# A change to a kernel

A Trainium2 kernel in Tile for eight cores. Each change is traced through the code before it is run; then its result is given, and at the end why.

## The inputs

From the reference program:

~~~python
kernel_name = 'mk_prb_d1_jaxref_r8_d83dfd'
_drawn_inputs = setup_float32
def setup_float32(seed: int=0):
    np.random.seed(seed)
    _w = jnp.asarray
    def _L0_attn_setup():
        import jax, jax.numpy as jnp
        import numpy as np
        H = 32
        G = 8
        D = 128
        HID = 512
        THETA = 10000.0
        def _rope(x, pos):
            half = D // 2
            inv_freq = 1.0 / THETA ** (jnp.arange(0, half, dtype=jnp.float32) / half)
            ang = pos[:, None].astype(jnp.float32) * inv_freq[None, :]
            cos = jnp.cos(ang)[None, None]
            sin = jnp.sin(ang)[None, None]
            x1, x2 = (x[..., :half], x[..., half:])
            return jnp.concatenate([x1 * cos - x2 * sin, x1 * sin + x2 * cos], axis=-1)
        key = jax.random.key(0)
        ks = jax.random.split(key, 9)
        s = 0.02
        return {'hidden_states': jax.random.normal(ks[0], (1, 256, HID), jnp.float32), 'Wq': jax.random.normal(ks[1], (HID, H * D), jnp.float32) * s, 'bq': jnp.zeros((H * D,), jnp.float32), 'Wk': jax.random.normal(ks[2], (HID, G * D), jnp.float32) * s, 'bk': jnp.zeros((G * D,), jnp.float32), 'Wv': jax.random.normal(ks[3], (HID, G * D), jnp.float32) * s, 'bv': jnp.zeros((G * D,), jnp.float32), 'Wo': jax.random.normal(ks[4], (H * D, HID), jnp.float32) * s, 'bo': jnp.zeros((HID,), jnp.float32)}
    _L0_attn_in = _L0_attn_setup()
    def _L0_ffn_setup():
        import jax, jax.numpy as jnp
        import numpy as np
        ALPHA = 32
        R = 16
        SCALING = ALPHA / R
        key = jax.random.key(0)
        k1, k2, k3, k4 = jax.random.split(key, 4)
        B_, S, D = (4, 256, 512)
        H, r, O = (8, R, 512)
        x = jax.random.normal(k1, (B_, S, D), dtype=jnp.float32)
        A = jax.random.normal(k2, (H, r, D), dtype=jnp.float32) * 0.02
        Bm = jax.random.normal(k3, (H, O, r), dtype=jnp.float32) * 0.02
        Wr = jax.random.normal(k4, (H, D), dtype=jnp.float32) * 0.02
        br = jnp.zeros((H,), dtype=jnp.float32)
        return {'x': x, 'A': A, 'B': Bm, 'Wr': Wr, 'br': br}
    _L0_ffn_in = _L0_ffn_setup()
    _d = {'L0_attn_hidden_states': _L0_attn_in['hidden_states'], 'L0_attn_Wq': _L0_attn_in['Wq'], 'L0_attn_bq': _L0_attn_in['bq'], 'L0_attn_Wk': _L0_attn_in['Wk'], 'L0_attn_bk': _L0_attn_in['bk'], 'L0_attn_Wv': _L0_attn_in['Wv'], 'L0_attn_bv': _L0_attn_in['bv'], 'L0_attn_Wo': _L0_attn_in['Wo'], 'L0_attn_bo': _L0_attn_in['bo'], 'L0_ffn_A': _L0_ffn_in['A'], 'L0_ffn_B': _L0_ffn_in['B'], 'L0_ffn_Wr': _L0_ffn_in['Wr'], 'L0_ffn_br': _L0_ffn_in['br']}
    _x0 = _d['L0_attn_hidden_states']
    _d['L0_attn_hidden_states'] = jax.random.normal(jax.random.fold_in(jax.random.key(0), 1), (1, 1024, 512), dtype=_x0.dtype)
    del _x0
    return _d
def setup_float32(seed=0):
    import zlib
    import numpy as np
    out = dict(_drawn_inputs(seed))
    spreads = {'L0_attn_bq': (0.0, 0.8),
     'L0_attn_bk': (0.0, 0.8),
     'L0_attn_bv': (0.0, 0.1),
     'L0_attn_bo': (0.0, 0.1),
     'L0_ffn_br': (0.0, 0.1)}
    factors = {'L0_attn_Wq': 6.127, 'L0_attn_Wk': 5.973}
    for name, (base, spread) in spreads.items():
        noise = np.random.default_rng([zlib.crc32(name.encode()), seed]).standard_normal(out[name].shape)
        drawn = base * np.exp(spread * noise) if base else spread * noise
        out[name] = jnp.asarray(drawn.astype(out[name].dtype))
    for name, factor in factors.items():
        out[name] = (out[name] * factor).astype(out[name].dtype)
    return out
def setup_inputs():
    return {k: jnp.asarray(v).astype(jnp.bfloat16) for k, v in setup_float32(0).items()}
~~~

## The kernel

This version passes the check below.

~~~python
import numpy as np
import ml_dtypes
from concourse import mybir, bass
F32 = mybir.dt.float32
BF = mybir.dt.bfloat16
ACT = mybir.ActivationFunctionType
ALU = mybir.AluOpType
AX = mybir.AxisListType
ALL = ("core_a", "core_b", "hbm")
GROUPS = [list(range(8))]
S = 1024
HID = 512
D = 128
H = 4
KT = HID // 128
NT = S // 128
EPS = 1e-5
def input_shard_spec():
    return {
        "L0_attn_Wq": (None, ALL),
        "L0_attn_bq": (ALL,),
        "L0_attn_Wk": (None, ALL),
        "L0_attn_bk": (ALL,),
        "L0_attn_Wv": (None, ALL),
        "L0_attn_bv": (ALL,),
        "L0_attn_Wo": (ALL, None),
    }
def _tables():
    half = D // 2
    inv = (1.0 / 10000.0 ** (np.arange(half, dtype=np.float32) / half)).astype(np.float32)
    ang = inv[:, None] * np.arange(S, dtype=np.float32)[None, :]
    c, s = np.cos(ang), np.sin(ang)
    cos = np.concatenate([c, c], 0)
    sin = np.concatenate([s, -s], 0)
    return cos.astype(ml_dtypes.bfloat16), sin.astype(ml_dtypes.bfloat16)
def _consts():
    ident = np.eye(128, dtype=np.float32)
    sel = np.zeros((128, 240), np.float32)
    for q in range(128):
        sel[q, 112 + q % 16] = 1.0
    return np.concatenate([ident, sel], 1).astype(ml_dtypes.bfloat16)
def kernel(tc, ins, outs):
    nc = tc.nc
    x = ins["L0_attn_hidden_states"]
    out = outs[0]
    cos_np, sin_np = _tables()
    cos_d = nc.inline_tensor(cos_np, name="rope_cos")
    sin_d = nc.inline_tensor(sin_np, name="rope_sin")
    const_d = nc.inline_tensor(_consts(), name="pe_consts")
    pid = nc.sync.partition_id()
    with (
        tc.sbuf_pool(name="w", bufs=1) as wp,
        tc.sbuf_pool(name="st", bufs=2) as sp,
        tc.sbuf_pool(name="pp", bufs=18) as pp,
        tc.psum_pool(name="ps", bufs=3) as ps,
        tc.psum_pool(name="pm", bufs=2) as pm,
        tc.psum_pool(name="pc", bufs=1) as pc,
        tc.psum_pool(name="pa", bufs=1) as pa,
    ):
        cst = wp.tile([128, 368], BF, name="cst")
        ident = cst[:, 0:128]
        wk = wp.tile([128, KT, D], BF, name="wk")
        wv = wp.tile([128, KT, D], BF, name="wv")
        wq = wp.tile([128, KT, H * D], BF, name="wq")
        wo = wp.tile([128, H, HID], BF, name="wo")
        cos = wp.tile([128, S], BF, name="cos")
        sin = wp.tile([128, S], BF, name="sin")
        braw = wp.tile([8, D], BF, name="braw")
        bvb = wp.tile([128, D], BF, name="bvb")
        x01 = wp.tile([128, 2, HID], BF, name="x01")
        x23 = wp.tile([128, 2, HID], BF, name="x23")
        x45 = wp.tile([128, 2, HID], BF, name="x45")
        x67 = wp.tile([128, 2, HID], BF, name="x67")
        xp = [x01, x23, x45, x67]
        xv2 = x[0].rearrange("(c t p) f -> c p t f", t=2, p=128)
        nc.sync.dma_start(out=x01[:, 0], in_=xv2[0, :, 0])
        nc.scalar.dma_start(out=cst[:], in_=const_d[:, :])
        nc.sync.dma_start(out=x01[:, 1], in_=xv2[0, :, 1])
        nc.scalar.dma_start(out=wk[:], in_=ins["L0_attn_Wk"][:, :].rearrange("(k p) n -> p k n", p=128))
        nc.sync.dma_start(out=x23[:], in_=xv2[1])
        nc.scalar.dma_start(out=wq[:], in_=ins["L0_attn_Wq"][:, :].rearrange("(k p) n -> p k n", p=128))
        nc.sync.dma_start(out=braw[0:4, :], in_=ins["L0_attn_bq"][:].rearrange("(h d) -> h d", d=D))
        nc.sync.dma_start(out=braw[4:5, :], in_=ins["L0_attn_bk"][:].rearrange("(h d) -> h d", d=D))
        nc.sync.dma_start(out=cos[:], in_=cos_d[:, :])
        nc.sync.dma_start(out=sin[:], in_=sin_d[:, :])
        nc.sync.dma_start(out=wv[:], in_=ins["L0_attn_Wv"][:, :].rearrange("(k p) n -> p k n", p=128))
        nc.sync.dma_start(out=x45[:], in_=xv2[2])
        nc.sync.dma_start(out=bvb[:], in_=ins["L0_attn_bv"][:].partition_broadcast(128))
        nc.sync.dma_start(out=x67[:], in_=xv2[3])
        nc.sync.dma_start(out=wo[:], in_=ins["L0_attn_Wo"][:, :].rearrange("(h p) n -> p h n", p=128))
        xo = wp.tile([128, HID], BF, name="xo")
        xv = x[0].rearrange("(i r p) f -> i r p f", i=NT, r=8)
        for i in range(NT):
            nc.sync.dma_start(out=xo[i * 16:(i + 1) * 16, :], in_=xv[i, bass.ds(pid, 1), :, :].rearrange("o p f -> (o p) f"))
        a_raw = wp.tile([128, HID], BF, name="a_raw")
        nc.sync.dma_start(out=a_raw[:], in_=ins["L0_ffn_A"][:, :, :].rearrange("h r d -> (h r) d"))
        wr_raw = wp.tile([8, HID], BF, name="wr_raw")
        nc.sync.dma_start(out=wr_raw[:], in_=ins["L0_ffn_Wr"][:, :])
        b_raw = wp.tile([128, KT, 8, 16], BF, name="b_raw")
        for k in range(KT):
            nc.sync.dma_start(out=b_raw[:, k], in_=ins["L0_ffn_B"][:, k * 128:(k + 1) * 128, :].rearrange("h o r -> o h r"))
        bob = wp.tile([128, HID], BF, name="bob")
        nc.sync.dma_start(out=bob[:], in_=ins["L0_attn_bo"][:].partition_broadcast(128))
        brb = wp.tile([128, 8], BF, name="brb")
        nc.sync.dma_start(out=brb[:], in_=ins["L0_ffn_br"][:].partition_broadcast(128))
        epsc = wp.tile([128, 1], F32, name="epsc")
        nc.gpsimd.memset(epsc[:], EPS)
        v1 = wp.tile([128, NT, D + 1], BF, name="v1")
        nc.gpsimd.memset(v1[:, :, D:D + 1], 1.0)
        bt = pm.tile([128, 8], BF, name="bt", tag="m")
        nc.tensor.transpose(bt[:, 0:5], braw[0:5, :], ident[0:5, 0:5])
        bcol = wp.tile([128, 8], F32, name="bcol")
        nc.vector.tensor_copy(bcol[:, 0:5], bt[:, 0:5])
        xnT = [wp.tile([128, KT, 256], BF, name=f"xnT{c}") for c in range(4)]
        qkT = [wp.tile([128, H + 1, 256], BF, name=f"qkT{c}") for c in range(4)]
        def layer_norm(t, eng):
            st = sp.tile([128, 6], F32, name="bst", tag="bst")
            nc.vector.bn_stats(st[:], t)
            mv = sp.tile([128, 2], F32, name="mv", tag="mv")
            nc.vector.bn_aggr(mv[:], st[:])
            rs = sp.tile([128, 1], F32, name="rs", tag="rs")
            nc.scalar.activation(rs[:], mv[:, 1:2], ACT.Ln, bias=epsc[:])
            rs2 = sp.tile([128, 1], F32, name="rs2", tag="rs2")
            nc.scalar.activation(rs2[:], rs[:], ACT.Exp, scale=-0.5)
            xn = sp.tile([128, HID], BF, name="xn", tag="xn", bufs=4)
            eng.tensor_scalar(xn[:], t, mv[:, 0:1], rs2[:], op0=ALU.subtract, op1=ALU.mult)
            return xn
        def transpose_to(dst, xn):
            tp = pm.tile([128, KT, 128], BF, name="tp", tag="m")
            for k in range(KT):
                nc.tensor.transpose(tp[:, k, :], xn[:, k * 128:(k + 1) * 128], ident)
            nc.vector.tensor_copy(dst, tp[:])
        def qkv(c):
            hs = slice(c * 256, c * 256 + 256)
            for a in range(2):
                xn = layer_norm(xp[c][:, a, :], nc.vector if c < 2 else nc.gpsimd)
                transpose_to(xnT[c][:, :, a * 128:(a + 1) * 128], xn)
            qb = sp.tile([128, H + 1, 256], BF, name="qb", tag="qb")
            for g in ((4, 0), (1, 2), (3,)):
                q = ps.tile([128, 2, 256], F32, name="q", tag="s")
                for n, u in enumerate(g):
                    w = wk if u == 4 else wq[:, :, u * D:(u + 1) * D]
                    for k in range(KT):
                        nc.tensor.matmul(q[:, n, :], lhsT=w[:, k, :], rhs=xnT[c][:, k, :], start=k == 0, stop=k == KT - 1)
                    nc.scalar.activation(qb[:, u, :], q[:, n, :], ACT.Identity, bias=bcol[:, u:u + 1])
            ra = sp.tile([128, H + 1, 256], BF, name="ra", tag="ra")
            rb = sp.tile([128, H + 1, 256], BF, name="rb", tag="rb")
            cb = lambda t, lo, hi: t[lo:hi, hs].unsqueeze(1).to_broadcast([hi - lo, H + 1, 256])
            nc.vector.tensor_tensor(ra[:], qb[:], cb(cos, 0, 128), op=ALU.mult)
            nc.vector.tensor_tensor(rb[0:64], qb[64:128], cb(sin, 64, 128), op=ALU.mult)
            nc.vector.tensor_tensor(rb[64:128], qb[0:64], cb(sin, 0, 64), op=ALU.mult)
            nc.vector.tensor_tensor(qkT[c][:], ra[:], rb[:], op=ALU.add)
            for a in range(2):
                t = 2 * c + a
                vp = pm.tile([128, D], F32, name="vp", tag="m")
                for k in range(KT):
                    nc.tensor.matmul(vp[:], lhsT=xnT[c][:, k, a * 128:(a + 1) * 128], rhs=wv[:, k, :], start=k == 0, stop=k == KT - 1)
                nc.vector.tensor_tensor(v1[:, t, 0:D], vp[:], bvb[:], op=ALU.add)
        scale = 1.0 / float(np.sqrt(D))
        probs = {}
        def scores(i):
            order = [i] + list(range(i))
            for j in order:
                s = ps.tile([128, 512], F32, name="s", tag="s")
                nc.tensor.matmul(s[:], lhsT=qkT[j // 2][:, 4, (j % 2) * 128:(j % 2) * 128 + 128], rhs=qkT[i // 2][:, 0:4, (i % 2) * 128:(i % 2) * 128 + 128], start=True, stop=True)
                p = pp.tile([128, H, 128], BF, name="p", tag="p")
                nc.scalar.activation(p[:].rearrange("p h q -> p (h q)"), s[:], ACT.Exp, scale=scale)
                if j == i:
                    nc.gpsimd.affine_select(out=p[:], in_=p[:], pattern=[[0, H], [1, 128]], base=0, channel_multiplier=-1, compare_op=ALU.is_ge, fill=0.0)
                probs[i, j] = p
        def context(i):
            order = list(range(i)) + [i]
            c = pc.tile([128, 2, 512], F32, name="c", tag="c")
            for h in range(H):
                o = c[:, h // 2, (h % 2) * 129:(h % 2) * 129 + 129]
                for n, j in enumerate(order):
                    nc.tensor.matmul(o, lhsT=probs[i, j][:, h, :], rhs=v1[:, j, :], start=n == 0, stop=n == i)
            cv = c[:, :, 0:258].rearrange("p b (h e) -> p b h e", e=129)
            r = sp.tile([128, 2, 2], F32, name="r", tag="r")
            nc.vector.reciprocal(r[:], cv[:, :, :, 128])
            cn = sp.tile([128, 2, 2, 128], BF, name="cn", tag="cn")
            nc.vector.tensor_tensor(cn[:], cv[:, :, :, 0:128], r[:].unsqueeze(3).to_broadcast([128, 2, 2, 128]), op=ALU.mult)
            tp = pm.tile([128, H, 128], BF, name="ctp", tag="m")
            for h in range(H):
                nc.tensor.transpose(tp[:, h, :], cn[:, h // 2, h % 2, :], ident)
            ct = sp.tile([128, H, 128], BF, name="ct", tag="ct")
            nc.vector.tensor_copy(ct[:], tp[:])
            op = pm.tile([128, HID], F32, name="op", tag="m")
            for h in range(H):
                nc.tensor.matmul(op[:], lhsT=ct[:, h, :], rhs=wo[:, h, :], start=h == 0, stop=h == H - 1)
            part = sp.tile([128, HID], BF, name="part", tag="part", bufs=3)
            nc.scalar.activation(part[:], op[:], ACT.Copy)
            return part
        def ffn():
            xn = layer_norm(xo[:], nc.vector)
            xoT = wp.tile([128, KT, 128], BF, name="xoT")
            transpose_to(xoT[:], xn)
            aT = wp.tile([128, KT, 128], BF, name="aT")
            transpose_to(aT[:], a_raw)
            wt = pm.tile([128, KT, 8], BF, name="wt", tag="m")
            for k in range(KT):
                nc.tensor.transpose(wt[:, k, :], wr_raw[:, k * 128:(k + 1) * 128], ident[0:8, 0:8])
            wrT = wp.tile([128, KT, 8], BF, name="wrT")
            nc.vector.tensor_copy(wrT[:], wt[:])
            bt2 = pm.tile([128, KT, 128], BF, name="bt2", tag="m")
            for k in range(KT):
                nc.tensor.transpose(bt2[:, k, :], b_raw[:, k].rearrange("p h r -> p (h r)"), ident)
            bT = wp.tile([128, HID], BF, name="bT")
            nc.vector.tensor_copy(bT[:], bt2[:].rearrange("p k o -> p (k o)"))
            lo = pm.tile([128, 256], F32, name="lo", tag="m")
            for k in range(KT):
                nc.tensor.matmul(lo[:, 0:128], lhsT=xoT[:, k, :], rhs=aT[:, k, :], start=k == 0, stop=k == KT - 1)
            for k in range(KT):
                nc.tensor.matmul(lo[:, 128:136], lhsT=xoT[:, k, :], rhs=wrT[:, k, :], start=k == 0, stop=k == KT - 1)
            lg = sp.tile([128, 8], F32, name="lg", tag="lg")
            nc.vector.tensor_tensor(lg[:], lo[:, 128:136], brb[:], op=ALU.add)
            mx = sp.tile([128, 1], F32, name="mx", tag="mx")
            nc.vector.tensor_reduce(mx[:], lg[:], AX.X, ALU.max, negate=True)
            ex = sp.tile([128, 8], F32, name="ex", tag="ex")
            sm = sp.tile([128, 1], F32, name="sm", tag="sm")
            nc.scalar.activation(ex[:], lg[:], ACT.Exp, bias=mx[:], accum_out=sm[:])
            rc = sp.tile([128, 1], F32, name="rc", tag="rc")
            nc.vector.reciprocal(rc[:], sm[:])
            sc = sp.tile([128, 8], F32, name="sc", tag="sc")
            nc.vector.tensor_scalar(sc[:], ex[:], rc[:], 16.0, op0=ALU.mult, op1=ALU.mult)
            ls = sp.tile([128, 8, 16], BF, name="ls", tag="ls")
            nc.vector.tensor_tensor(ls[:], lo[:, 0:128].rearrange("p (h r) -> p h r", h=8), sc[:].unsqueeze(2).to_broadcast([128, 8, 16]), op=ALU.mult)
            lt = pm.tile([128, 128], BF, name="lt", tag="m")
            nc.tensor.transpose(lt[:], ls[:].rearrange("p h r -> p (h r)"), ident)
            lsT = wp.tile([128, 128], BF, name="lsT")
            nc.vector.tensor_copy(lsT[:], lt[:])
            xb = wp.tile([128, HID], F32, name="xb")
            nc.gpsimd.tensor_tensor(xb[:], xo[:], bob[:], op=ALU.add)
            return lsT, bT, xb
        recvs = [wp.tile([128, HID], BF, name=f"recv{i}") for i in range(NT)]
        ev0 = wp.tile([96, 8, HID], BF, name="ev0")
        ev1 = wp.tile([32, 8, HID], BF, name="ev1")
        acc = pa.tile([128, HID], F32, name="acc", tag="a")
        slot = [0, 0, 1, 1, 2, 3, 4, 5]
        ov = out[0].rearrange("(i r p) f -> i p r f", i=NT, r=8)
        with tc.collective(replica_groups=GROUPS, shared_outs=[r[:] for r in recvs] + [ev0[:], ev1[:]], sems=8) as cc:
            pend = {}
            def send(i, part):
                inc = cc.remote_dma_broadcast_einops(recvs[i][:], part[:], remote_sem=cc.sems[slot[i]], rearrange="R (S p) f -> S (R p) f")
                pend.setdefault(slot[i], []).append((i, inc))
                if i == NT - 1 or slot[i + 1] != slot[i]:
                    got = pend[slot[i]]
                    cc.wait_inc(cc.sems[slot[i]], sum(g[1] for g in got), acquire=[recvs[g[0]][:] for g in got])
            def reduce(i):
                nc.tensor.matmul(acc[:], lhsT=cst[:, 240 - 16 * i:368 - 16 * i], rhs=recvs[i][:], start=False, stop=i in (5, NT - 1), skip_group_check=i > 5)
            def gather(lo, hi, dst, sem, name):
                o = wp.tile([128, HID], BF, name=name)
                nc.vector.tensor_tensor(o[lo:hi], acc[lo:hi], xb[lo:hi], op=ALU.add)
                inc = cc.remote_dma_broadcast_einops(dst[:], o[lo:hi], remote_sem=sem, repeat="R p f -> S p R f")
                cc.wait_inc(sem, inc, acquire=[dst[:]])
                for i in range(lo // 16, hi // 16):
                    a = i * 16 - lo
                    (nc.sync if i % 2 else nc.scalar).dma_start(out=ov[i], in_=dst[a:a + 16])
            qkv(0)
            qkv(1)
            scores(0)
            scores(1)
            parts = {}
            for i in range(NT):
                if i == 0:
                    qkv(2)
                if i == 2:
                    qkv(3)
                if i == 3:
                    lsT, bT, xb = ffn()
                    nc.tensor.matmul(acc[:], lhsT=lsT[:], rhs=bT[:], start=True, stop=False)
                if i >= 1 and i + 1 < NT:
                    scores(i + 1)
                part = context(i)
                send(i, part)
                if i >= 4:
                    reduce(i - 4)
            reduce(4)
            reduce(5)
            gather(0, 96, ev0, cc.sems[6], "o0")
            reduce(6)
            reduce(7)
            gather(96, 128, ev1, cc.sems[7], "o1")
~~~

## The check

Each version is built for the chip and then run in the instruction-level simulator with its race detector on. The run must end, and the outputs must be finite and agree with the reference within bounds. A version can fail by a data race, a semaphore race, a deadlock, NaN or inf, wrong values, a read of memory that it has not written, or a refusal by the build. The simulator fills memory that was never written with NaN and refuses most reads of bytes that still belong to an earlier tile. Tile gives a tile its slot at its first write; tiles of one tag take their slots in the order in which the code first writes them, while other ready work may be reordered; a deadlock over slots is found when the kernel is built.

## Change 1, to the kernel above

~~~diff
--- before.py
+++ after.py
@@ -57,6 +57,16 @@
         tc.psum_pool(name="pc", bufs=1) as pc,
         tc.psum_pool(name="pa", bufs=1) as pa,
     ):
+        warm = wp.tile([128, HID], BF, name="warm")
+        nc.gpsimd.memset(warm[:], 0.0)
+        epsc = wp.tile([128, 2], F32, name="epsc")
+        nc.gpsimd.memset(epsc[:, 0:1], EPS)
+        nc.gpsimd.memset(epsc[:, 1:2], -0.5)
+        v1 = wp.tile([128, NT, D + 1], BF, name="v1")
+        nc.gpsimd.memset(v1[:, :, D:D + 1], 1.0)
+        wps = ps.tile([128, HID], F32, name="wps", tag="s")
+        for _ in range(8):
+            nc.tensor.matmul(wps[:], lhsT=warm[:, 0:128], rhs=warm[:], start=True, stop=True)
         cst = wp.tile([128, 368], BF, name="cst")
         ident = cst[:, 0:128]
         wk = wp.tile([128, KT, D], BF, name="wk")
@@ -66,32 +76,28 @@
         cos = wp.tile([128, S], BF, name="cos")
         sin = wp.tile([128, S], BF, name="sin")
         braw = wp.tile([8, D], BF, name="braw")
-        bvb = wp.tile([128, D], BF, name="bvb")
-        x01 = wp.tile([128, 2, HID], BF, name="x01")
-        x23 = wp.tile([128, 2, HID], BF, name="x23")
-        x45 = wp.tile([128, 2, HID], BF, name="x45")
-        x67 = wp.tile([128, 2, HID], BF, name="x67")
-        xp = [x01, x23, x45, x67]
+        xp = [wp.tile([128, 2, HID], BF, name=f"x{c}") for c in range(4)]
         xv2 = x[0].rearrange("(c t p) f -> c p t f", t=2, p=128)
-        nc.sync.dma_start(out=x01[:, 0], in_=xv2[0, :, 0])
+        nc.sync.dma_start(out=xp[0][:, 0], in_=xv2[0, :, 0])
         nc.scalar.dma_start(out=cst[:], in_=const_d[:, :])
-        nc.sync.dma_start(out=x01[:, 1], in_=xv2[0, :, 1])
+        nc.sync.dma_start(out=xp[0][:, 1], in_=xv2[0, :, 1])
         nc.scalar.dma_start(out=wk[:], in_=ins["L0_attn_Wk"][:, :].rearrange("(k p) n -> p k n", p=128))
-        nc.sync.dma_start(out=x23[:], in_=xv2[1])
+        nc.sync.dma_start(out=braw[0:4, :], in_=ins["L0_attn_bq"][:].rearrange("(h d) -> h d", d=D))
         nc.scalar.dma_start(out=wq[:], in_=ins["L0_attn_Wq"][:, :].rearrange("(k p) n -> p k n", p=128))
-        nc.sync.dma_start(out=braw[0:4, :], in_=ins["L0_attn_bq"][:].rearrange("(h d) -> h d", d=D))
         nc.sync.dma_start(out=braw[4:5, :], in_=ins["L0_attn_bk"][:].rearrange("(h d) -> h d", d=D))
-        nc.sync.dma_start(out=cos[:], in_=cos_d[:, :])
-        nc.sync.dma_start(out=sin[:], in_=sin_d[:, :])
+        nc.sync.dma_start(out=braw[5:6, :], in_=ins["L0_attn_bv"][:].rearrange("(h d) -> h d", d=D))
+        nc.sync.dma_start(out=xp[1][:], in_=xv2[1])
+        nc.sync.dma_start(out=cos[:, 0:512], in_=cos_d[:, 0:512])
+        nc.sync.dma_start(out=sin[:, 0:512], in_=sin_d[:, 0:512])
         nc.sync.dma_start(out=wv[:], in_=ins["L0_attn_Wv"][:, :].rearrange("(k p) n -> p k n", p=128))
-        nc.sync.dma_start(out=x45[:], in_=xv2[2])
-        nc.sync.dma_start(out=bvb[:], in_=ins["L0_attn_bv"][:].partition_broadcast(128))
-        nc.sync.dma_start(out=x67[:], in_=xv2[3])
+        nc.sync.dma_start(out=xp[2][:], in_=xv2[2])
+        nc.sync.dma_start(out=xp[3][:], in_=xv2[3])
+        nc.sync.dma_start(out=cos[:, 512:1024], in_=cos_d[:, 512:1024])
+        nc.sync.dma_start(out=sin[:, 512:1024], in_=sin_d[:, 512:1024])
         nc.sync.dma_start(out=wo[:], in_=ins["L0_attn_Wo"][:, :].rearrange("(h p) n -> p h n", p=128))
         xo = wp.tile([128, HID], BF, name="xo")
         xv = x[0].rearrange("(i r p) f -> i r p f", i=NT, r=8)
-        for i in range(NT):
-            nc.sync.dma_start(out=xo[i * 16:(i + 1) * 16, :], in_=xv[i, bass.ds(pid, 1), :, :].rearrange("o p f -> (o p) f"))
+        nc.sync.dma_start(out=xo[:], in_=xv[:, bass.ds(pid, 1), :, :].rearrange("i o p f -> i (o p) f"))
         a_raw = wp.tile([128, HID], BF, name="a_raw")
         nc.sync.dma_start(out=a_raw[:], in_=ins["L0_ffn_A"][:, :, :].rearrange("h r d -> (h r) d"))
         wr_raw = wp.tile([8, HID], BF, name="wr_raw")
@@ -99,65 +105,84 @@
         b_raw = wp.tile([128, KT, 8, 16], BF, name="b_raw")
         for k in range(KT):
             nc.sync.dma_start(out=b_raw[:, k], in_=ins["L0_ffn_B"][:, k * 128:(k + 1) * 128, :].rearrange("h o r -> o h r"))
-        bob = wp.tile([128, HID], BF, name="bob")
-        nc.sync.dma_start(out=bob[:], in_=ins["L0_attn_bo"][:].partition_broadcast(128))
+        bob = wp.tile([1, HID], BF, name="bob")
+        nc.sync.dma_start(out=bob[:], in_=ins["L0_attn_bo"][:].rearrange("(o f) -> o f", o=1))
         brb = wp.tile([128, 8], BF, name="brb")
         nc.sync.dma_start(out=brb[:], in_=ins["L0_ffn_br"][:].partition_broadcast(128))
-        epsc = wp.tile([128, 1], F32, name="epsc")
-        nc.gpsimd.memset(epsc[:], EPS)
-        v1 = wp.tile([128, NT, D + 1], BF, name="v1")
-        nc.gpsimd.memset(v1[:, :, D:D + 1], 1.0)
+        one = wp.tile([1, 128], BF, name="one")
+        nc.gpsimd.memset(one[:], 1.0)
         bt = pm.tile([128, 8], BF, name="bt", tag="m")
-        nc.tensor.transpose(bt[:, 0:5], braw[0:5, :], ident[0:5, 0:5])
+        nc.tensor.transpose(bt[:, 0:6], braw[0:6, :], ident[0:6, 0:6])
         bcol = wp.tile([128, 8], F32, name="bcol")
-        nc.vector.tensor_copy(bcol[:, 0:5], bt[:, 0:5])
+        nc.vector.tensor_copy(bcol[:, 0:6], bt[:, 0:6])
         xnT = [wp.tile([128, KT, 256], BF, name=f"xnT{c}") for c in range(4)]
         qkT = [wp.tile([128, H + 1, 256], BF, name=f"qkT{c}") for c in range(4)]
-        def layer_norm(t, eng):
+        def layer_norm(t):
             st = sp.tile([128, 6], F32, name="bst", tag="bst")
             nc.vector.bn_stats(st[:], t)
             mv = sp.tile([128, 2], F32, name="mv", tag="mv")
             nc.vector.bn_aggr(mv[:], st[:])
             rs = sp.tile([128, 1], F32, name="rs", tag="rs")
-            nc.scalar.activation(rs[:], mv[:, 1:2], ACT.Ln, bias=epsc[:])
-            rs2 = sp.tile([128, 1], F32, name="rs2", tag="rs2")
-            nc.scalar.activation(rs2[:], rs[:], ACT.Exp, scale=-0.5)
+            nc.gpsimd.tensor_scalar(rs[:], mv[:, 1:2], epsc[:, 0:1], epsc[:, 1:2], op0=ALU.add, op1=ALU.pow)
             xn = sp.tile([128, HID], BF, name="xn", tag="xn", bufs=4)
-            eng.tensor_scalar(xn[:], t, mv[:, 0:1], rs2[:], op0=ALU.subtract, op1=ALU.mult)
+            nc.vector.tensor_scalar(xn[:], t, mv[:, 0:1], rs[:], op0=ALU.subtract, op1=ALU.mult)
             return xn
-        def transpose_to(dst, xn):
+        def transpose_to(dst, xn, act=False):
             tp = pm.tile([128, KT, 128], BF, name="tp", tag="m")
             for k in range(KT):
                 nc.tensor.transpose(tp[:, k, :], xn[:, k * 128:(k + 1) * 128], ident)
-            nc.vector.tensor_copy(dst, tp[:])
+            if act:
+                nc.scalar.activation(dst, tp[:], ACT.Copy)
+            else:
+                nc.vector.tensor_copy(dst, tp[:])
         def qkv(c):
             hs = slice(c * 256, c * 256 + 256)
             for a in range(2):
-                xn = layer_norm(xp[c][:, a, :], nc.vector if c < 2 else nc.gpsimd)
-                transpose_to(xnT[c][:, :, a * 128:(a + 1) * 128], xn)
+                xn = layer_norm(xp[c][:, a, :])
+                transpose_to(xnT[c][:, :, a * 128:(a + 1) * 128], xn, act=c > 0)
             qb = sp.tile([128, H + 1, 256], BF, name="qb", tag="qb")
-            for g in ((4, 0), (1, 2), (3,)):
+            groups = ((4, 0), (1, 2), (3,))
+            qs = []
+            for g in groups:
                 q = ps.tile([128, 2, 256], F32, name="q", tag="s")
-                for n, u in enumerate(g):
-                    w = wk if u == 4 else wq[:, :, u * D:(u + 1) * D]
-                    for k in range(KT):
-                        nc.tensor.matmul(q[:, n, :], lhsT=w[:, k, :], rhs=xnT[c][:, k, :], start=k == 0, stop=k == KT - 1)
-                    nc.scalar.activation(qb[:, u, :], q[:, n, :], ACT.Identity, bias=bcol[:, u:u + 1])
+                qs.append(q)
+                if c > 0:
+                    for n, u in enumerate(g):
+                        w = wk if u == 4 else wq[:, :, u * D:(u + 1) * D]
+                        for k in range(KT):
+                            nc.tensor.matmul(q[:, n, :], lhsT=w[:, k, :], rhs=xnT[c][:, k, :], start=k == 0, stop=k == KT - 1)
+                        nc.scalar.activation(qb[:, u, :], q[:, n, :], ACT.Identity, bias=bcol[:, u:u + 1])
+            if c == 0:
+                for a in range(2):
+                    for q, g in zip(qs, groups):
+                        for n, u in enumerate(g):
+                            w = wk if u == 4 else wq[:, :, u * D:(u + 1) * D]
+                            for k in range(KT):
+                                nc.tensor.matmul(q[:, n, a * 128:a * 128 + 128], lhsT=w[:, k, :], rhs=xnT[c][:, k, a * 128:a * 128 + 128], start=k == 0, stop=k == KT - 1)
+                            if a == 1:
+                                nc.scalar.activation(qb[:, u, :], q[:, n, :], ACT.Identity, bias=bcol[:, u:u + 1])
             ra = sp.tile([128, H + 1, 256], BF, name="ra", tag="ra")
             rb = sp.tile([128, H + 1, 256], BF, name="rb", tag="rb")
             cb = lambda t, lo, hi: t[lo:hi, hs].unsqueeze(1).to_broadcast([hi - lo, H + 1, 256])
-            nc.vector.tensor_tensor(ra[:], qb[:], cb(cos, 0, 128), op=ALU.mult)
-            nc.vector.tensor_tensor(rb[0:64], qb[64:128], cb(sin, 64, 128), op=ALU.mult)
-            nc.vector.tensor_tensor(rb[64:128], qb[0:64], cb(sin, 0, 64), op=ALU.mult)
-            nc.vector.tensor_tensor(qkT[c][:], ra[:], rb[:], op=ALU.add)
+            if c == 0:
+                nc.vector.tensor_tensor(ra[:], qb[:], cb(cos, 0, 128), op=ALU.mult)
+                nc.vector.tensor_tensor(rb[0:64], qb[64:128], cb(sin, 64, 128), op=ALU.mult)
+                nc.vector.tensor_tensor(rb[64:128], qb[0:64], cb(sin, 0, 64), op=ALU.mult)
+            else:
+                sw = sp.tile([128, H + 1, 256], BF, name="sw", tag="sw")
+                nc.sync.dma_start(out=sw[0:64], in_=qb[64:128])
+                nc.sync.dma_start(out=sw[64:128], in_=qb[0:64])
+                nc.gpsimd.tensor_tensor(ra[:], qb[:], cb(cos, 0, 128), op=ALU.mult)
+                nc.vector.tensor_tensor(rb[:], sw[:], cb(sin, 0, 128), op=ALU.mult)
+            nc.vector.tensor_tensor(qkT[c][:], ra[:], rb[:], op=ALU.subtract)
+            vp = pm.tile([128, 2, D], F32, name="vp", tag="m")
             for a in range(2):
-                t = 2 * c + a
-                vp = pm.tile([128, D], F32, name="vp", tag="m")
                 for k in range(KT):
-                    nc.tensor.matmul(vp[:], lhsT=xnT[c][:, k, a * 128:(a + 1) * 128], rhs=wv[:, k, :], start=k == 0, stop=k == KT - 1)
-                nc.vector.tensor_tensor(v1[:, t, 0:D], vp[:], bvb[:], op=ALU.add)
+                    nc.tensor.matmul(vp[:, a], lhsT=xnT[c][:, k, a * 128:(a + 1) * 128], rhs=wv[:, k, :], start=k == 0, stop=k == KT - 1)
+            nc.vector.tensor_copy(v1[:, 2 * c:2 * c + 2, 0:D], vp[:])
         scale = 1.0 / float(np.sqrt(D))
         probs = {}
+        rall = wp.tile([128, NT, 2, 2], F32, name="rall")
         def scores(i):
             order = [i] + list(range(i))
             for j in order:
@@ -176,15 +201,15 @@
                 for n, j in enumerate(order):
                     nc.tensor.matmul(o, lhsT=probs[i, j][:, h, :], rhs=v1[:, j, :], start=n == 0, stop=n == i)
             cv = c[:, :, 0:258].rearrange("p b (h e) -> p b h e", e=129)
-            r = sp.tile([128, 2, 2], F32, name="r", tag="r")
-            nc.vector.reciprocal(r[:], cv[:, :, :, 128])
+            r = rall[:, i]
+            nc.vector.reciprocal(r, cv[:, :, :, 128])
             cn = sp.tile([128, 2, 2, 128], BF, name="cn", tag="cn")
-            nc.vector.tensor_tensor(cn[:], cv[:, :, :, 0:128], r[:].unsqueeze(3).to_broadcast([128, 2, 2, 128]), op=ALU.mult)
+            nc.vector.tensor_tensor(cn[:], cv[:, :, :, 0:128], r.unsqueeze(3).to_broadcast([128, 2, 2, 128]), op=ALU.mult)
             tp = pm.tile([128, H, 128], BF, name="ctp", tag="m")
             for h in range(H):
                 nc.tensor.transpose(tp[:, h, :], cn[:, h // 2, h % 2, :], ident)
             ct = sp.tile([128, H, 128], BF, name="ct", tag="ct")
-            nc.vector.tensor_copy(ct[:], tp[:])
+            nc.vector.tensor_scalar(ct[:], tp[:], bcol[:, 5:6], None, op0=ALU.add)
             op = pm.tile([128, HID], F32, name="op", tag="m")
             for h in range(H):
                 nc.tensor.matmul(op[:], lhsT=ct[:, h, :], rhs=wo[:, h, :], start=h == 0, stop=h == H - 1)
@@ -192,11 +217,11 @@
             nc.scalar.activation(part[:], op[:], ACT.Copy)
             return part
         def ffn():
-            xn = layer_norm(xo[:], nc.vector)
+            xn = layer_norm(xo[:])
             xoT = wp.tile([128, KT, 128], BF, name="xoT")
             transpose_to(xoT[:], xn)
             aT = wp.tile([128, KT, 128], BF, name="aT")
-            transpose_to(aT[:], a_raw)
+            transpose_to(aT[:], a_raw, act=True)
             wt = pm.tile([128, KT, 8], BF, name="wt", tag="m")
             for k in range(KT):
                 nc.tensor.transpose(wt[:, k, :], wr_raw[:, k * 128:(k + 1) * 128], ident[0:8, 0:8])
@@ -206,7 +231,7 @@
             for k in range(KT):
                 nc.tensor.transpose(bt2[:, k, :], b_raw[:, k].rearrange("p h r -> p (h r)"), ident)
             bT = wp.tile([128, HID], BF, name="bT")
-            nc.vector.tensor_copy(bT[:], bt2[:].rearrange("p k o -> p (k o)"))
+            nc.scalar.activation(bT[:], bt2[:].rearrange("p k o -> p (k o)"), ACT.Copy)
             lo = pm.tile([128, 256], F32, name="lo", tag="m")
             for k in range(KT):
                 nc.tensor.matmul(lo[:, 0:128], lhsT=xoT[:, k, :], rhs=aT[:, k, :], start=k == 0, stop=k == KT - 1)
@@ -229,16 +254,16 @@
             nc.tensor.transpose(lt[:], ls[:].rearrange("p h r -> p (h r)"), ident)
             lsT = wp.tile([128, 128], BF, name="lsT")
             nc.vector.tensor_copy(lsT[:], lt[:])
-            xb = wp.tile([128, HID], F32, name="xb")
-            nc.gpsimd.tensor_tensor(xb[:], xo[:], bob[:], op=ALU.add)
-            return lsT, bT, xb
+            nc.tensor.matmul(acc[:], lhsT=lsT[:], rhs=bT[:], start=True, stop=False)
+            nc.tensor.matmul(acc[:], lhsT=ident, rhs=xo[:], start=False, stop=False)
+            nc.tensor.matmul(acc[:], lhsT=one[:], rhs=bob[:], start=False, stop=False)
         recvs = [wp.tile([128, HID], BF, name=f"recv{i}") for i in range(NT)]
-        ev0 = wp.tile([96, 8, HID], BF, name="ev0")
-        ev1 = wp.tile([32, 8, HID], BF, name="ev1")
         acc = pa.tile([128, HID], F32, name="acc", tag="a")
-        slot = [0, 0, 1, 1, 2, 3, 4, 5]
+        slot = [0, 0, 0, 1, 1, 2, 3, 4]
+        stops = (4, 6, 7)
         ov = out[0].rearrange("(i r p) f -> i p r f", i=NT, r=8)
-        with tc.collective(replica_groups=GROUPS, shared_outs=[r[:] for r in recvs] + [ev0[:], ev1[:]], sems=8) as cc:
+        evs = [wp.tile([80, 8, HID], BF, name="ev0"), wp.tile([32, 8, HID], BF, name="ev1"), wp.tile([16, 8, HID], BF, name="ev2")]
+        with tc.collective(replica_groups=GROUPS, shared_outs=[r[:] for r in recvs] + [e[:] for e in evs], sems=8) as cc:
             pend = {}
             def send(i, part):
                 inc = cc.remote_dma_broadcast_einops(recvs[i][:], part[:], remote_sem=cc.sems[slot[i]], rearrange="R (S p) f -> S (R p) f")
@@ -246,38 +271,43 @@
                 if i == NT - 1 or slot[i + 1] != slot[i]:
                     got = pend[slot[i]]
                     cc.wait_inc(cc.sems[slot[i]], sum(g[1] for g in got), acquire=[recvs[g[0]][:] for g in got])
-            def reduce(i):
-                nc.tensor.matmul(acc[:], lhsT=cst[:, 240 - 16 * i:368 - 16 * i], rhs=recvs[i][:], start=False, stop=i in (5, NT - 1), skip_group_check=i > 5)
-            def gather(lo, hi, dst, sem, name):
-                o = wp.tile([128, HID], BF, name=name)
-                nc.vector.tensor_tensor(o[lo:hi], acc[lo:hi], xb[lo:hi], op=ALU.add)
-                inc = cc.remote_dma_broadcast_einops(dst[:], o[lo:hi], remote_sem=sem, repeat="R p f -> S p R f")
-                cc.wait_inc(sem, inc, acquire=[dst[:]])
-                for i in range(lo // 16, hi // 16):
-                    a = i * 16 - lo
-                    (nc.sync if i % 2 else nc.scalar).dma_start(out=ov[i], in_=dst[a:a + 16])
+            def reduce(*tiles):
+                for i in tiles:
+                    nc.tensor.matmul(acc[:], lhsT=cst[:, 240 - 16 * i:368 - 16 * i], rhs=recvs[i][:], start=False, stop=i in stops, skip_group_check=i > 4)
+            def gather(n, first, last):
+                lo, hi = first * 16, last * 16 + 16
+                q0 = lo // 32 * 32
+                o = wp.tile([128, HID], BF, name=f"o{n}")
+                nc.vector.tensor_copy(o[q0:hi, 0:256], acc[q0:hi, 0:256])
+                nc.scalar.activation(o[q0:hi, 256:512], acc[q0:hi, 256:512], ACT.Copy)
+                sem = cc.sems[5 + n]
+                inc = cc.remote_dma_broadcast_einops(evs[n][:], o[lo:hi], remote_sem=sem, repeat="R p f -> S p R f")
+                cc.wait_inc(sem, inc, acquire=[evs[n][:]])
+                for i in range(first, last + 1):
+                    k = (i - first) * 16
+                    (nc.sync if i % 2 else nc.scalar).dma_start(out=ov[i], in_=evs[n][k:k + 16])
             qkv(0)
             qkv(1)
             scores(0)
             scores(1)
-            parts = {}
             for i in range(NT):
                 if i == 0:
                     qkv(2)
                 if i == 2:
                     qkv(3)
                 if i == 3:
-                    lsT, bT, xb = ffn()
-                    nc.tensor.matmul(acc[:], lhsT=lsT[:], rhs=bT[:], start=True, stop=False)
+                    ffn()
                 if i >= 1 and i + 1 < NT:
                     scores(i + 1)
                 part = context(i)
                 send(i, part)
-                if i >= 4:
-                    reduce(i - 4)
-            reduce(4)
+                if i == 4:
+                    reduce(0, 1, 2)
+                if i == 6:
+                    reduce(3, 4)
+                    gather(0, 0, 4)
             reduce(5)
-            gather(0, 96, ev0, cc.sems[6], "o0")
             reduce(6)
+            gather(1, 5, 6)
             reduce(7)
-            gather(96, 128, ev1, cc.sems[7], "o1")
+            gather(2, 7, 7)
~~~

### Trace

1. Hunks in order.
   - New `warm`, `epsc` [128,2], `v1` memsets, and `wps` (pool `ps`, tag `s`) with eight matmuls.
   - x tiles become `xp` list; loads are reordered; `braw` row 5 takes bv; cos/sin load in halves; `xo` loads in one DMA; `bob` becomes [1,512]; `one` is new.
   - `bcol` widens to 6 columns; `layer_norm` uses a GpSimd pow; `transpose_to` gains a ScalarE copy.
   - `qkv`: chunk 0 splits matmuls by `a`; RoPE has two branches and a changed final op; `vp` merges two tiles and drops the bias.
   - `rall` replaces `r`; `ct` adds `bcol[:, 5:6]`.
   - `ffn` puts residual and bo into `acc`.
   - `slot`, `stops`, `evs`, `reduce`, `gather` are regrouped: three gathers on sems 5 to 7.

2. Warm-up. Does `wps` hold a slot that `q` needs? It has no reader, so its release depends only on its own eight matmuls, which read `warm`, memset to zero. Tag `s` has three slots; chunk 0 first writes three `q` tiles, and the third waits only for those matmuls. PSUM banks are 3 + 2 + 2 (`c`, 4 KiB) + 1 = 8, unchanged.

3. Loads. `braw[0:6]` is written by three DMAs (rows 0:4, 4:5, 5:6) before `transpose(bt[:, 0:6], braw[0:6, :], ident[0:6, 0:6])`. Cos columns 0:512 serve chunks 0 and 1; 512:1024 serve chunks 2 and 3. All are written in program order before their reads, and Tile tracks the dependencies.
   `xo[:]` is [128,512] while its source is `i (o p) f`, that is [8,16,512]. Element counts agree at 65536 and the row order i*16+p equals the old one. Whether the builder accepts different shapes is not decided by a printed line; the values in that order would be right.

4. Layer norm. `rs = (var + EPS) ** -0.5`, scalars from `epsc[:, 0:1]` and `[:, 1:2]`, both F32 in SBUF and memset first. This equals exp(-0.5 ln(var+eps)). GpSimd touches only SBUF here, so the ban on PSUM operands is kept. The Trainium skill does not say whether GpSimd has pow.

5. Chunk 0 projections. For a=0, q tile 0 runs a group at n=0 columns 0:128, then n=1 columns 256:384; for a=1, columns 128:256, then 384:512. Can a later `start` damage an earlier result in the bank? By the Trainium skill's PSUM page a first matmul clears has_written bits over the bank, not data, and every k loop finishes before the next group begins. Finished sums stay. ScalarE reads `q[:, n, :]` only when a is 1, with both halves present.

6. RoPE. The tables are untouched: `sin = np.concatenate([s, -s], 0)`, so partitions 0:64 hold +s and 64:128 hold -s. The reference needs x1·c − x2·s on the low half and x1·s + x2·c on the high half.
   - Old code: rb low = x2·(−s), rb high = x1·(+s), joined by `op=ALU.add`: right.
   - New c>0: `sw[0:64]` = x2 and `sw[64:128]` = x1; `rb = sw * cb(sin, 0, 128)` gives low x2·s, high −x1·s; `op=ALU.subtract` gives x1c − x2s and x2c + x1s: right.
   - New c=0: the old lines remain, `rb[0:64], qb[64:128], cb(sin, 64, 128)` = −x2·s and `rb[64:128], qb[0:64], cb(sin, 0, 64)` = x1·s.
   The shared last line is `qkT[c][:], ra[:], rb[:], op=ALU.subtract`, outside the if. Low becomes x1c + x2s, high x2c − x1s.
   So is chunk 0 rotated by the negative angle? Yes, for all positions 0 to 255, q heads and k alike.

7. Does that cancel in the scores? With both q_i and k_j in chunk 0, the product depends on −(i−j) in place of i−j, which is not symmetric for random q and k. With i in a later chunk and j in chunk 0, the angle becomes i+j. Only j=i survives, and position 0.
   Size: Wq and Wk have deviation near 0.12 over 512 normalized inputs, so q and k are near 2.7 each and scaled scores spread by about 7. The softmax is sharp, so the chosen keys change. Values near 0.45 through Wo give an attention term around half the unit-size residual. All rows from 1 on are affected, strongly in tiles 0 and 1. The numbers stay finite: exp sees scores of the same size as before.

8. The bv move. `ct` is [d, h, q], and attention weights sum to 1, so adding bv per partition d after normalization equals adding it to v. `bcol` is F32, written earlier. `vp` [128,2,128] F32 is 1 KiB, one bank; its two groups run in sequence.

9. FFN and `acc`. The start matmul runs at i=3, then `ident`×`xo` and the K=1 `one`×`bob`; `reduce(0, 1, 2)` comes at i=4, later in TensorE order. `acc` is bound before `ffn()` is called. Residual and bo are each added once.

10. Sends. Slots [0,0,0,1,1,2,3,4] wait at i = 2, 4, 5, 6, 7; gathers use sems 5, 6, 7 of 8. `reduce(3, 4)` at i=6 follows slot 1's wait. Rows for gather 1: lo=80, hi=112, q0=64; both halves of `o[64:112]` are written before `o[80:112]` is sent. Gather 2: lo=112, q0=96. Both starts are quadrant starts. `evs` have 80, 32 and 16 partitions, matching. ScalarE and VectorE both read `acc`'s bank, and Tile orders same-bank accesses within a tensor, so no collision follows.
   The later matmuls after stop at 4 carry `skip_group_check=i > 4`; stops 4, 6, 7 match the reads.

11. The certain fault is step 6: chunk 0 rotates by the wrong sign on every schedule and core, while memory, semaphores and slots trace clean. The unknowns are the `xo` shape and GpSimd pow, neither shown to fail. The forecast is a finished run with finite but wrong outputs.

Verdict before the run: it gives wrong values (chance of passing: 4 in 100).

### Result

The version was refused by the build.

~~~text
AssertionError: tensor_scalar on nc.gpsimd: op0=add and op1=pow must each be one of bypass, add, subtract, mult, max, min, is_equal, is_gt, is_ge, is_le, is_lt, the Pool engine's TENSOR_SCALAR op set (neuron-cc: NCC_IXCG966 "Instruction engine check failed (Pool)"; a bit-vector op pair is a Vector-engine-only form there, NCC_IBIR766). not_equal and the bit-vector ops run on nc.vector.tensor_scalar; divide, pow, mod and abs_max on neither engine's tensor_scalar
~~~

## Trying a fix

The build refuses `nc.gpsimd.tensor_scalar` in `layer_norm` because its `op1=ALU.pow` is outside the Pool list; `op0=add` is on it. The message adds that pow is on neither engine's tensor_scalar, so `nc.vector` is no cure. Step 4 had left this open. The change set it off by replacing the Ln and Exp activations with that line. A repair must supply (var + EPS) ** -0.5 otherwise: Ln with bias `epsc[:, 0:1]`, then Exp with scale -0.5, is the form that passed. The -0.5 column then has no reader. No other printed line uses pow. Behind the refusal stands step 6: chunk 0 keeps its old `rb` signs, but the shared last line subtracts. It needs add for chunk 0 only, since the swapped form of later chunks needs subtract.

~~~diff
--- before.py
+++ after.py
@@ -60,7 +60,6 @@
         warm = wp.tile([128, HID], BF, name="warm")
         nc.gpsimd.memset(warm[:], 0.0)
-        epsc = wp.tile([128, 2], F32, name="epsc")
+        epsc = wp.tile([128, 1], F32, name="epsc")
         nc.gpsimd.memset(epsc[:, 0:1], EPS)
-        nc.gpsimd.memset(epsc[:, 1:2], -0.5)
         v1 = wp.tile([128, NT, D + 1], BF, name="v1")
         nc.gpsimd.memset(v1[:, :, D:D + 1], 1.0)
@@ -124,7 +123,9 @@
             nc.vector.bn_aggr(mv[:], st[:])
             rs = sp.tile([128, 1], F32, name="rs", tag="rs")
-            nc.gpsimd.tensor_scalar(rs[:], mv[:, 1:2], epsc[:, 0:1], epsc[:, 1:2], op0=ALU.add, op1=ALU.pow)
+            nc.scalar.activation(rs[:], mv[:, 1:2], ACT.Ln, bias=epsc[:, 0:1])
+            rs2 = sp.tile([128, 1], F32, name="rs2", tag="rs2")
+            nc.scalar.activation(rs2[:], rs[:], ACT.Exp, scale=-0.5)
             xn = sp.tile([128, HID], BF, name="xn", tag="xn", bufs=4)
-            nc.vector.tensor_scalar(xn[:], t, mv[:, 0:1], rs[:], op0=ALU.subtract, op1=ALU.mult)
+            nc.vector.tensor_scalar(xn[:], t, mv[:, 0:1], rs2[:], op0=ALU.subtract, op1=ALU.mult)
             return xn
         def transpose_to(dst, xn, act=False):
@@ -175,5 +176,5 @@
                 nc.gpsimd.tensor_tensor(ra[:], qb[:], cb(cos, 0, 128), op=ALU.mult)
                 nc.vector.tensor_tensor(rb[:], sw[:], cb(sin, 0, 128), op=ALU.mult)
-            nc.vector.tensor_tensor(qkT[c][:], ra[:], rb[:], op=ALU.subtract)
+            nc.vector.tensor_tensor(qkT[c][:], ra[:], rb[:], op=ALU.add if c == 0 else ALU.subtract)
             vp = pm.tile([128, 2, D], F32, name="vp", tag="m")
             for a in range(2):
~~~

No pow remains, and Ln, Exp and the two-scalar multiply are forms of the passing kernel. Chunk 0 now adds its negated low half and later chunks subtract theirs, so both rotate by the same angle. The patch adds only the small `rs2` tag, two slots of one F32 column. The risk is a fault that the refusal hid: the one-DMA `xo` load has unequal shapes, and the narrow gathers are untried. These weigh less than the two mended faults. Chance of passing: 80 in 100.

The patched version passed the check.

The run confirms that the patched version builds and agrees with the reference; it was not run on a chip. The patch cures both faults. It gives up the GpSimd form of the root. "The patch adds only the small `rs2` tag" is false: it also puts an Ln and an Exp activation back on ScalarE. No run tested the sign hunk alone.

## Why change 1 failed

The deciding rule comes from the build's message: an instruction form on an engine has its own set of ops, and both ops of the pair must be in it. Before the change the root came from ScalarE's Ln and Exp, and the only pair that `layer_norm` gave GpSimd was subtract and mult, both in the set.

For the second fault the rule is that the joining op must match the sign already in `rb`: add where the table has made x2·s negative in the low half, subtract where it is positive.

The trace in hindsight. Step 4 went wrong. It checked the operands' memory, dtype and values, noted that it had nothing on whether GpSimd has pow, and went on; step 11 then set the unknown aside as not "shown to fail". The forecast of a finished run with finite but wrong outputs, and the verdict of wrong values, were therefore false: the build made no program to run. The changed line names engine, instruction form and both ops, and the kernel before the change used no `ALU.pow` anywhere, so the pair had no precedent there. Knowing the Pool op set would have settled it.

Step 6's fault is real in the code, and the patched version mends it. Its effect on the outputs was not run, since the build refusal comes first. Step 3's doubt about the `xo` shapes closes: the patched version keeps that DMA and passes.

To carry over. When a change puts an arithmetic op on GpSimd `tensor_scalar`, check each of `op0` and `op1` against the Pool engine's set for that instruction form; `pow` is refused there even when operands, memory and arithmetic are right. By the same message, `divide`, `pow`, `mod` and `abs_max` are refused on VectorE's `tensor_scalar` too, so moving the line to that engine would not have helped.
